# A change to a kernel

A Trainium2 kernel in raw Bass. Each change is traced through the code before it is run; then its result is given, and at the end why.

## The inputs

From the reference program:

~~~python
kernel_name = 'mk_decoder_postln_d1_seqx_r4_81af96'
~~~

The reference program's inputs, by name, type and shape:

~~~text
x: float32 [4, 512, 512]
ctx_2048: float32 [4, 512, 512]
L0_attn_W_K: float32 [16, 128, 512]
L0_attn_W_Q: float32 [16, 128, 512]
L0_attn_W_V: float32 [16, 128, 512]
L0_attn_W_O: float32 [512, 2048]
L0_xattn_gamma: float32 []
L0_ffn_W_g: float32 [2048, 512]
L0_ffn_W_u: float32 [2048, 512]
L0_ffn_W_d: float32 [512, 2048]
~~~

## The kernel

This version passes the check below. Parts that the changes do not touch are left out, as marked.

~~~python
import math
from contextlib import ExitStack
from dataclasses import dataclass
import numpy as np
import concourse.bass as bass
from concourse import mybir
F32 = mybir.dt.float32
F32R = mybir.dt.float32r
BF16 = mybir.dt.bfloat16
ALU = mybir.AluOpType
ACT = mybir.ActivationFunctionType
AX = mybir.AxisListType
P = 128
B, S, D = 4, 512, 512
H, DH = 16, 128
XH, XD = 8, 64
HID = 2048
NT = S // P
NC = D // P
NHT = HID // P
SPLIT = ((0, 0), (0, 1), (1, 0))
SCALE = 1.0 / math.sqrt(DH)
XSCALE = 1.0 / math.sqrt(XD)
# ... lines 24 to 29 left out
class Norm:
    def __init__(self, ctx, nc, name):
# ... lines 32 to 36 left out
        sem = lambda n: ctx.enter_context(nc.semaphore(f"{name}_{n}"))
# ... lines 38 to 42 left out
def wait_apart(eng, k, sem, value):
    if not isinstance(value, int):
        if eng.engine not in k.wait_value:
            k.wait_value[eng.engine] = eng.alloc_register("wait_value")
        eng.reg_mov(k.wait_value[eng.engine], value)
        value = k.wait_value[eng.engine]
    eng.wait_ge(k.ready, 1)
    eng.wait_ge(sem, value)
def start_at_one(nc, k, *sems):
    for sem in sems:
        nc.vector.memset(k.unused[:, k.started:k.started + 1], 0.0).then_inc(sem, 1)
        k.started += 1
class Plan:
# ... lines 56 to 58 left out
        self.slab = ctx.enter_context(nc.sbuf_tensor("plan", [P, kib * self.K // 4], F32))
        self.base = nc.sbuf_base - kib * self.K
    def at(self, name, kib, shape, dt=F32):
        return self.nc.alloc_sbuf_tensor_at(name, shape, dt, offset=self.base + kib * self.K)
# ... lines 63 to 69 left out
class ContextRows:
    def __init__(self, ctx, nc, context, gamma):
        sb = lambda n, shape: ctx.enter_context(nc.sbuf_tensor(n, shape, F32))
        sem = lambda n: ctx.enter_context(nc.semaphore(n))
        self.context, self.gamma_in = context, gamma
        self.tiles = context.rearrange("b (t p) d -> p (b t) d", p=P)
        self.kept = nc.dram_tensor("context_halves", (B, S, 2, D), F32).ap()
        self.kept_tiles = self.kept.rearrange("b (t p) k d -> p (b t) k d", p=P)
# ... lines 78 to 98 stand in the diff
        wait_apart(pool, k, self.split_hi, n + 1)
        nc.gpsimd.tensor_tensor(halves[:, 1, :], raw, halves[:, 0, :].bitcast(F32), ALU.subtract).then_inc(self.split_done, 1)
# ... lines 101 to 110 stand in the diff
    def __init__(self, ctx, nc):
        sem = lambda n: ctx.enter_context(nc.semaphore(n))
        self.gu = [nc.dram_tensor(f"sign_{n}_kept", (P, NC, HID), BF16).ap() for n in ("g", "u")]
        self.d = nc.dram_tensor("sign_d_kept", (P, NHT * D), F32).ap()
        self.kept, self.loaded = sem("signs_kept"), sem("signs_loaded")
    def make_room(self, plan):
        self.gT, self.uT = [plan.at(f"w{n}T", 76 + 16 * i, [P, NC, HID], BF16) for i, n in enumerate("gu")]
# ... lines 118 to 121 left out
def norm_stats(nc, dve, k, norm, tiles, eps, n, first=False):
# ... lines 123 to 125 left out
        last = nc.vector.bn_stats(norm.stats[:, t, :], x)
    last.then_inc(norm.stats_done, 1)
    norm_var(nc, dve, k, norm, eps, n)
def norm_var(nc, dve, k, norm, eps, n):
    wait_apart(dve, k, norm.stats_done, n + 1)
    for t in range(NT):
        last = nc.vector.bn_aggr(norm.mv[:, t, :], norm.stats[:, t, :])
    last.then_inc(norm.aggr_done, 1)
    dve.wait_ge(norm.aggr_done, n + 1)
    nc.vector.tensor_scalar(norm.var[:], norm.mv[:, :, 1], eps, None, ALU.add).then_inc(norm.var_ready, 1)
def norm_apply(nc, dve, norm, tiles, outs, n, each=False):
    dve.wait_ge(norm.rstd_ready, n + 1)
    for t, x in enumerate(tiles):
        last = nc.vector.tensor_scalar(outs[t], x, norm.mv[:, t, 0:1], norm.rstd[:, t:t + 1],
                                       ALU.subtract, ALU.mult)
# ... lines 141 to 145 left out
    last = nc.vector.bn_stats(norm.stats[:, t, :], x)
# ... lines 147 to 151 left out
    last = nc.vector.tensor_scalar(out, x, norm.mv[:, t, 0:1], norm.rstd[:, t:t + 1], ALU.subtract, ALU.mult)
# ... lines 153 to 159 left out
def attention(nc, ctx, plan, banks, x_in, wk, wq, wv, wo, wg, wu, wd, acc, signs, rows, k, norm, cross):
    x_v = x_in.rearrange("b (t p) d -> p (b t) d", p=P)
    E, R = 4, 32
# ... lines 163 to 167 left out
    s_at = [sum(P * (u + 1) for u in range(t)) for t in range(NT)]
# ... lines 169 to 171 left out
    SLAB = PCOLS + VCOLS
# ... lines 173 to 175 left out
    sem = lambda n: ctx.enter_context(nc.semaphore(n))
    halves_of = lambda n, kib, step, shape: [plan.at(f"{n}_{p}", kib + step * i, shape, F32R) for i, p in enumerate(("hi", "lo"))]
    raw = dict(zip(("wk", "wq", "wv", "wo"), rows.nat))
# ... lines 179 to 185 stand in the diff
    turned = plan.at("turned", 105, [P, E, SLAB])
    placed = [plan.at("placed", 112, [P, E, SLAB]), plan.at("placed_last", 76, [P, E, SLAB])]
    f_turned = plan.at("f_turned", 119, [P, D])
    sign_gu = [plan.at(f"sign_{n}", 121 + i, [P, NC, P], BF16) for i, n in enumerate("gu")]
    sign_d = plan.at("sign_d", 123, [P, D])
    halves = plan.at("ctx_halves", 125, [P, 2, D], F32R)
# ... lines 192 to 197 stand in the diff
    scratch = [nc.dram_tensor(f"turned_scratch{i}", (P, E, SLAB), F32).ap() for i in range(2)]
    k_bank, q_bank, v_bank, z_bank = banks[0:4]
    s_bank = banks[4:8]
    FIRST = ITEMS - B
    Z_BANK = (z_bank, k_bank, z_bank, k_bank)
    X_BANK = {t: s_bank[t] if t < NT else (z_bank, s_bank[0], z_bank, s_bank[1])[t % NT] for t in range(B * NT)}
    x_loaded = [sem(f"x_loaded{t}") for t in range(B * NT)]
    w_loaded = {n: sem(f"{n}_loaded") for n in raw}
    w_turn = {n: sem(f"{n}_turn_done") for n in raw}
    w_hi = {n: sem(f"{n}_hi") for n in raw}
    w_lo = {n: sem(f"{n}_lo") for n in raw}
    f_loaded = {n: sem(f"{n}_loaded") for n in ("wg", "wu", "wd")}
    f_turn, signed, signs_kept = sem("ffn_turned"), sem("ffn_signed"), signs.kept
    xt_full, xt_hi, xt_lo = sem("xt_full"), sem("xt_hi"), sem("xt_lo")
    k_full, k_hi, k_lo = sem("k_full"), sem("k_hi"), sem("k_lo")
# ... lines 213 to 218 stand in the diff
    z_full, z_hi, z_lo = sem("z_full"), sem("z_hi"), sem("z_lo")
    o_full, o_added = sem("o_full"), sem("o_added")
# ... lines 221 to 229 left out
    def load_output(eng, h):
        for e in range(E):
            eng.dma_start(raw["wo"][e * R:(e + 1) * R, :].rearrange("s (g r) -> s g r", r=R),
                          wo[:, bass.ds(h * DH + e * R, R)].rearrange("(g s) r -> s g r", s=R)).then_inc(w_loaded["wo"], 16)
# ... lines 234 to 243 left out
    def sync(sp):
        def exchange(i, par, loads=None, landing=0):
# ... lines 246 to 250 left out
            if landing:
                sp.wait_ge(w_lo["wo"], H)
# ... lines 253 to 256 left out
            for c in range(E):
                sp.dma_start(placed[landing][c * R:(c + 1) * R, :, :],
                             scratch[par][:, c, :].rearrange("(a r) x -> r a x", a=E)).then_inc(landed, 16)
# ... lines 260 to 270 left out
        for name, w in (("wk", wk), ("wq", wq), ("wv", wv)):
            sp.wait_ge(w_turn[name], 1)
# ... lines 273 to 278 stand in the diff
            wait_apart(sp, k, signed, h * 3 + (m + 2))
            if m < 2:
                sp.dma_start(signs.gu[m][:, :, bass.ds(h * P, P)], sign_gu[m][:]).then_inc(signs_kept, 16)
# ... lines 282 to 296 stand in the diff
                load_projection(sp, "wk", wk, h + 2)
                load_projection(sp, "wq", wq, h + 2)
            if b == 2:
                wait_apart(sp, k, f_turn, h * 3 + 2)
                load_down(sp, h)
                if more:
                    wait_apart(sp, k, w_turn["wv"], h + 2)
                    load_projection(sp, "wv", wv, h + 2)
# ... lines 305 to 320 stand in the diff
        for b in range(B):
            step(H - 2, b, False)
        loads(H - 1, 0, False)
        exchange(FIRST + 2, 0, lambda: loads(H - 1, 1, False), landing=1)
        loads(H - 1, 2, False)
        exchange(FIRST + 3, 1)
        keep_signs(H - 1, 0)
# ... lines 328 to 335 stand in the diff
        cross.begin_sync(sp)
        rows.keep_halves(sp, halves, k, H - 1)
        sp.wait_ge(o_added, H * B * NT)
# ... lines 339 to 346 left out
    def gpsimd(pool):
        def weight_lo(name, n):
            pool.wait_ge(w_hi[name], n)
            tmp, out = weight_views(name, 1)
            hi = weight_views(name, 0)[1]
            nc.gpsimd.tensor_tensor(out, tmp, hi.bitcast(F32), ALU.subtract).then_inc(w_lo[name], 1)
        def halves_lo(i, par, landing=0):
            pool.wait_ge(pv_hi, i * 2 + 1)
            nc.gpsimd.tensor_tensor(v[par][1][:], landed_values(landing), v[par][0][:].bitcast(F32), ALU.subtract).then_inc(v_lo, 1)
            pool.wait_ge(pv_hi, i * 2 + 2)
            nc.gpsimd.tensor_tensor(pT[par][1][:], landed_probs(landing), pT[par][0][:].bitcast(F32), ALU.subtract).then_inc(p_lo, 1)
# ... lines 358 to 361 left out
        def step(h, b):
            if b == 0:
                weight_lo("wk", h + 2)
                weight_lo("wo", h + 1)
            if b == 1:
                weight_lo("wv", h + 2)
# ... lines 368 to 387 stand in the diff
            w = wT[name]
            n = 0
            for wp, xp in SPLIT:
# ... lines 391 to 393 left out
                for c in range(NC):
                    n += 1
                    last = nc.tensor.matmul(bank[:], w[wp][:, c * P:(c + 1) * P], xT[xp][:, c, b * S:(b + 1) * S],
# ... lines 397 to 403 stand in the diff
                last.then_inc(scores_full, 1)
        def values_product(i, b, bank):
            if not isinstance(i, int):
                pe.wait_ge(z_lo, i + 1)
            elif i > FIRST + 1:
                pe.wait_ge(z_lo, i)
            else:
                pe.wait_ge(z_lo, FIRST + 1)
# ... lines 412 to 421 left out
            last_mm.then_inc(z_full, 1)
        def output_product(i, second=0):
            pe.wait_ge(z_lo, i + 2)
# ... lines 425 to 428 left out
                    last_mm = nc.tensor.matmul(s_bank[t][:], zT[second][zp][:, t * P:(t + 1) * P], wT["wo"][wp][:],
                                               start=(n == 0), stop=(n == 2))
# ... lines 431 to 455 left out
        def step(h, b):
# ... lines 457 to 473 left out
            if new:
                pe.wait_ge(w_lo["wv"], h + 2)
# ... lines 476 to 493 left out
        pe.wait_ge(w_lo["wo"], H)
        values_product(FIRST, 0, Z_BANK[0])
        values_product(FIRST + 1, 1, Z_BANK[1])
        pe.wait_ge(logits_ready, ITEMS * NT)
        output_product(FIRST, 0)
# ... lines 499 to 509 stand in the diff
        output_product(FIRST + 3, 1)
        for unit in range(3, 8):
            cross.scores(pe, unit)
        pe.wait_ge(o_added, H * B * NT)
        cross.begin_tensor(pe)
    def scalar(act):
        def hi(out, bank, done):
            nc.scalar.copy(out, bank[:]).then_inc(done, 1)
        def weight_hi(name, n):
            act.wait_ge(w_turn[name], n)
            tmp, out = weight_views(name, 0)
            nc.scalar.copy(out, tmp).then_inc(w_hi[name], 1)
        def exps(i, par):
            for t in range(NT):
                cols = slice(s_at[t], s_at[t] + (t + 1) * P)
                act.wait_ge(logits_ready, i * NT + (t + 1))
                nc.scalar.activation(probs[:, cols], probs[:, cols], ACT.Exp, bias=low[:, par, t:t + 1], scale=-1.0,
                                     accum_out=total[:, par, t:t + 1]).then_inc(exp_done, 1)
        def halves_hi(i, par, landing=0):
            act.wait_ge(landed, i * (16 * E) + 16 * E)
            nc.scalar.copy(v[par][0][:], landed_values(landing)).then_inc(pv_hi, 1)
            nc.scalar.copy(pT[par][0][:], landed_probs(landing)).then_inc(pv_hi, 1)
        def sign(h, m):
            act.wait_ge(f_turn, h * 3 + (m + 2))
# ... lines 534 to 588 left out
        def z_hi_of(b):
            act.wait_ge(z_full, FIRST + b + 1)
# ... lines 591 to 602 left out
        z_hi_of(1)
        sign(H - 1, 1)
# ... lines 605 to 615 stand in the diff
        def lo(parts, bank, hi_done, n, done):
            dve.wait_ge(hi_done, n)
            nc.vector.tensor_tensor(parts[1][:], bank[:], parts[0][:].bitcast(F32), ALU.subtract).then_inc(done, 1)
# ... lines 619 to 622 left out
        def turn_weight(name, n):
# ... lines 624 to 626 left out
            nc.vector.transpose(*turn_views(w_turned[name][:], raw[name][:], name != "wo")).then_inc(w_turn[name], 1)
        def turn_ffn(name, h, m):
            dve.wait_ge(signed, h * 3 + m + 1)
            dve.wait_ge(f_loaded[name], h * (16 * E) + 16 * E)
            nc.vector.transpose(*turn_views(f_turned[:], raw_ffn[:, m % 2, :], m < 2)).then_inc(f_turn, 1)
        def rows_of_scores(i, par):
# ... lines 633 to 641 stand in the diff
                dve.wait_ge(exp_done, i * NT + (t + 1))
                at = s_at[t] + j * P
# ... lines 644 to 649 left out
        def turn_v(i, par):
            dve.wait_ge(v_full, i + 1)
            if not isinstance(i, int) or i > 0:
                dve.wait_ge(written, i * 16)
# ... lines 654 to 660 stand in the diff
                if n == 2:
                    turn_weight("wk", 1)
                if n == 4:
                    turn_weight("wv", 1)
# ... lines 665 to 668 left out
                nc.vector.tensor_tensor(xT[1][:, :, cols], X_BANK[n][:].rearrange("p (c n) -> p c n", n=P),
                                        xT[0][:, :, cols].bitcast(F32), ALU.subtract).then_inc(xt_lo, 1)
# ... lines 671 to 682 left out
        def add_outputs(i, b):
# ... lines 684 to 686 left out
            for t in range(NT):
                dve.wait_ge(o_full, i * NT + (t + 1))
                nc.vector.scalar_tensor_tensor(out=acc[:, b * NT + t, :], in0=s_bank[t][:], scalar=recip[:, b, t:t + 1],
                                               in1=acc[:, b * NT + t, :], op0=ALU.mult, op1=ALU.add).then_inc(o_added, 1)
        def step(h, b):
            i = h * B + b
            if b < 3:
                turn_weight(("wk", "wv", "wo")[b], h + 2)
            turn_probs(i + 2, b % 2)
            lo(kT, k_bank, k_hi, i + AHEAD + 1, k_lo)
# ... lines 697 to 708 stand in the diff
            for b in range(B):
                step(h, b)
        def z_lo_of(b):
            lo(zT[b % 2], Z_BANK[b], z_hi, FIRST + b + 1, z_lo)
# ... lines 713 to 723 left out
        turn_ffn("wd", H - 1, 2)
        dve.wait_ge(o_added, (FIRST + 1) * NT)
# ... lines 726 to 736 stand in the diff
        z_lo_of(3)
        for unit in range(3):
            cross.row_max(dve, unit)
# ... lines 740 to 743 left out
class CrossBegin:
    cp: object
    begin_sync: object
# ... lines 747 to 759 stand in the diff
@dataclass
class CrossEnd:
    exp_done: object
    scored: int
    pt_full: object
    z_scaled: object
    z_added: object
    pairs: int
    item_turned: object
# ... lines 769 to 781 stand in the diff
    z_gamma = plan.at("z_gamma", 147, [P, D])
    x_parts = source.pair
# ... lines 784 to 786 left out
    z_bank, score_bank, pt_bank = [bank[0], bank[3]], bank[1:3], bank[4:8]
    zeroed, applied = sem("x_zeroed"), sem("norm1_applied")
# ... lines 789 to 795 stand in the diff
    z_full, z_scaled, z_added = sem("xz_full"), sem("xz_scaled"), sem("xz_added")
    BEGIN_BANKS = (bank[1], bank[2], bank[3], bank[0])
    def bank_of(v):
# ... lines 799 to 804 stand in the diff
        return 0 <= n < limit
    def values_follow(b, h):
# ... lines 807 to 814 stand in the diff
        return b + 2 < B
    def tile_of(b, t):
# ... lines 817 to 823 left out
    def load_queries(sp, b, h):
        rows = slice(h % 2 * XD, (h % 2 + 1) * XD)
        if h % 2 == 0:
            wait_apart(sp, k, x_lo, b * PAIRS + h // 2)
# ... lines 828 to 837 stand in the diff
            load_queries(sp, 0, h)
    def sync(sp):
        def step(b, h):
            m = b * XH + h
            if exists(m + 4, ITEMS):
                nb, nh = ahead(b, h, 4)
                wait_apart(sp, k, scores_full, m * NT + 3 * NT)
                load_item(sp, nb, nh)
                load_queries(sp, nb, nh)
            if is_item(b, h, B - 2, 0):
# ... lines 848 to 860 stand in the diff
        nc.vector.tensor_scalar(tile, tile, norm1.mv[:, t, 0:1], norm1.rstd[:, t:t + 1], ALU.subtract, ALU.mult).then_inc(applied, 1)
    def queries_lo(pool, b, pair):
        wait_apart(pool, k, x_hi, b * PAIRS + pair)
        nc.gpsimd.tensor_tensor(x_parts[:, 1, :].bitcast(F32R), tile_of(b, pair), x_parts[:, 0, :], ALU.subtract).then_inc(x_lo, 1)
    def normalise(pool, m, q):
        wait_apart(pool, k, recip_ready, m + 1)
        for t in range(NT):
            nc.gpsimd.tensor_scalar(probs[q][:, t, :], probs[q][:, t, :], recip[:, q, t:t + 1], 1.0,
                                    ALU.mult, ALU.mult).then_inc(probs_ready, 1)
    def begin_gpsimd(pool):
# ... lines 871 to 875 left out
    def gpsimd(pool):
# ... lines 877 to 887 left out
        def step(b, h):
# ... lines 889 to 896 left out
            if pair_ends(b, h):
                wait_apart(pool, k, z_scaled, b * PAIRS + (h // 2 + 3))
                tile = tile_of(b, h // 2)
                nc.gpsimd.tensor_tensor(tile, z_gamma[:], tile, ALU.add).then_inc(z_added, 1)
            if normalises(b) and h == XH - 1:
                norm_gpsimd(nc, pool, norm1, k.minus_half, b + 2)
# ... lines 903 to 918 stand in the diff
        elif v >= 4:
            pe.wait_ge(exp_done, v - 3)
        if t == 0:
            pe.wait_ge(source.halves_loaded[h % 2], b * (32 * PAIRS) + 32 * (h // 2 + 1))
            if v < 2 * NT:
                pe.wait_ge(first_lo, h + 1)
            else:
                pe.wait_ge(xs_loaded[h % 2], b * (32 * PAIRS) + 32 * (h // 2))
        for p in range(2):
            last = nc.tensor.matmul(bank_of(v)[:], xs[h % 2][:, t * P:(t + 1) * P], cp[h % 2][:, p, :],
# ... lines 929 to 936 stand in the diff
            pe.wait_ge(probs_ready, u + NT)
        for t in range(NT):
            lt = nc.tensor.transpose(pt_bank[jt][:, t * P:(t + 1) * P], probs[q][:, t, jt * P:(jt + 1) * P], k.ident[:])
        lt.then_inc(pt_full, 1)
    def begin_tensor(pe):
# ... lines 942 to 948 stand in the diff
            m = b * XH + h
            par, pair = h % 2, h // 2
            for j in range(NT):
                u = m * NT + j
# ... lines 953 to 987 stand in the diff
            rows = slice(h * XD, (h + 1) * XD)
            nc.scalar.copy(xs[h][rows, :], acc[rows, 0, :]).then_inc(first_hi, 1)
    def queries_hi(act, b, pair):
        if b * PAIRS + pair > 1:
            for i in range(2):
                act.wait_ge(xs_loaded[i], 32 * (b * PAIRS + pair - 1))
        act.wait_ge(applied, b * NT + pair)
        nc.scalar.copy(x_parts[:, 0, :].bitcast(F32R), tile_of(b, pair)).then_inc(x_hi, 1)
# ... lines 996 to 999 left out
    def turned_hi(act, u, jt):
        act.wait_ge(pt_full, u + 1)
        nc.scalar.copy(pT[0][:, jt, :], pt_bank[jt][:]).then_inc(pt_hi, 1)
    def begin_scalar(act):
        for v in range(S_AHEAD - 1):
            exp_tile(act, v, v // NT, v % NT)
            if v == 2:
                queries_hi(act, 0, 1)
# ... lines 1008 to 1014 stand in the diff
            for j in range(NT):
                u = m * NT + j
                if u + S_AHEAD - 1 == UNITS:
                    nc.scalar.activation(k.unused[:, 14:15], k.ones[:, 0:1], ACT.Silu)
                if exists(u + S_AHEAD - 1, UNITS):
                    exp_tile(act, u + S_AHEAD - 1, (h + (j + S_AHEAD - 1) // NT) % 4, (j + S_AHEAD - 1) % NT)
                if exists(u + PT_AHEAD, UNITS):
                    turned_hi(act, u + PT_AHEAD, (j + PT_AHEAD) % NT)
# ... lines 1023 to 1041 stand in the diff
        nc.vector.tensor_scalar(tile, tile, norm1.mv[:, 0, 0:1], norm1.rstd[:, 0:1], ALU.subtract, ALU.mult).then_inc(first_applied, 1)
        for h in range(2):
            rows = slice(h * XD, (h + 1) * XD)
            other = slice((1 - h) * XD, (2 - h) * XD)
            dve.wait_ge(first_hi, h + 1)
            nc.vector.scalar_tensor_tensor(out=xs[h][other, :], in0=acc[rows, 0, :], scalar=1.0, in1=xs[h][rows, :].bitcast(F32),
                                           op0=ALU.mult, op1=ALU.subtract).then_inc(first_lo, 1)
    def tile_max(dve, v, q, t):
        dve.wait_ge(scores_full, v + 1)
        nc.vector.tensor_reduce(negmax[:, q, t:t + 1], bank_of(v)[:], AX.X, ALU.max, negate=True).then_inc(max_ready, 1)
    def row_max(dve, v):
        tile_max(dve, v, v // NT, v % NT)
    def turned_lo(dve, u, jt):
        dve.wait_ge(pt_hi, u + 1)
        nc.vector.tensor_tensor(pT[1][:, jt, :], pt_bank[jt][:], pT[0][:, jt, :].bitcast(F32), ALU.subtract).then_inc(pt_lo, 1)
# ... lines 1057 to 1062 left out
        last = nc.vector.bn_stats(norm1.stats[:, t, :], tile_of(b, t))
        if t == NT - 1:
            last.then_inc(norm1.stats_done, 1)
    def begin_vector(dve):
        start_at_one(nc, k, z_scaled, z_scaled, z_added)
        for v in range(3, S_AHEAD):
# ... lines 1069 to 1079 left out
            if v == 7:
                norm1_stats(dve, 1, 2)
                norm1_stats(dve, 1, 3)
# ... lines 1083 to 1088 stand in the diff
                if u in NORM1_STATS:
                    norm1_stats(dve, b + 2, NORM1_STATS.index(u))
                if u == NORM1_VAR:
                    norm_var(nc, dve, k, norm1, LN_EPS, b + 2)
            quantise_beside(dve, b * XH + u // NT - QUANT_FROM, u % NT)
        def quantise_beside(dve, i, j):
            if i == 0 and j == 0:
                dve.wait_ge(z_added, PAIRS + 1)
                dve.wait_ge(signs.kept, H * 48 + 1)
                dve.wait_ge(source.halves_kept, H * 16)
# ... lines 1099 to 1116 left out
        def step(b, h):
            m = b * XH + h
            for j in range(NT):
# ... lines 1120 to 1124 left out
                if j == 2 and exists(m + 2, ITEMS):
                    reciprocals(dve, m + 2, (h + 2) % 4)
                if j == 1 and h < NT and exists(b + 1, B):
# ... lines 1128 to 1142 stand in the diff
    E, R = 4, 32
    def __init__(self, ctx, nc, plan, acc, k, norm2, norm_q):
        sb = lambda n, shape, dt=F32: ctx.enter_context(nc.sbuf_tensor(n, shape, dt))
        sem = lambda n: ctx.enter_context(nc.semaphore(n))
# ... lines 1147 to 1149 left out
        self.turned = plan.at("x_turned", 116, [P, self.E, NC, NT, self.R], BF16)
# ... lines 1151 to 1205 left out
        last = self.nc.vector.tensor_reduce(self.amax[:, t:t + 1], self.xhat[:, t, :], AX.X, ALU.max, apply_absolute_value=True)
# ... lines 1207 to 1221 left out
        last = self.nc.vector.tensor_scalar(self.scaled[:, t, :], self.xhat[:, t, :], self.per_unit[:, t:t + 1], ROUND,
                                            ALU.mult, ALU.add)
# ... lines 1224 to 1228 left out
        last = self.nc.vector.tensor_scalar(self.xq[:, t, :], self.scaled[:, t, :], ROUND, 127.0, ALU.subtract, ALU.min)
# ... lines 1230 to 1237 left out
        last = self.nc.vector.transpose(self.turned[:, :, :, t, :].rearrange("p g c r -> p c g r"),
                                        self.xq[:, t, :].rearrange("p (g r c) -> p c g r", g=self.E, c=NC))
# ... lines 1240 to 1254 left out
def ffn(nc, ctx, plan, bank, acc, signs, out, quant, k, norm3, end):
    out_v = out.rearrange("b (t p) d -> p (b t) d", p=P)
    gT, uT = signs.gT, signs.uT
    E, R = quant.E, quant.R
# ... lines 1259 to 1261 left out
    sem = lambda n: ctx.enter_context(nc.semaphore(n))
# ... lines 1263 to 1389 left out
    def vector(dve):
# ... lines 1391 to 1396 left out
        def add_outputs(b):
            tiles = quant.tiles_of(b)
# ... lines 1399 to 1448 left out
        def norm3_beside(b, t):
            tiles = quant.tiles_of(b)
# ... lines 1451 to 1481 left out
        self.ident = sb("ident", [P, P])
        self.ones = sb("ones", [P, P])
        self.mask = sb("mask", [P, S])
# ... lines 1485 to 1492 left out
        last = nc.gpsimd.memset(x[:], value)
# ... lines 1494 to 1500 left out
def decoder_layer(nc, x, context, wk, wq, wv, wo, gamma, wg, wu, wd, out):
    with ExitStack() as ctx:
        acc = ctx.enter_context(nc.sbuf_tensor("acc", [P, B * NT, D], F32))
        k = Constants(ctx, nc)
        norms = [Norm(ctx, nc, n) for n in ("norm1", "norm2", "normq", "norm3")]
        signs = Signs(ctx, nc)
        rows = ContextRows(ctx, nc, context, gamma)
        plan = Plan(ctx, nc, 159)
        signs.make_room(plan)
        quant = Quantiser(ctx, nc, plan, acc, k, norms[1], norms[2])
        bank = [ctx.enter_context(nc.psum_tensor(f"bank{i}", [P, 512], F32)) for i in range(8)]
        cross, begin, end = cross_attention(nc, ctx, plan, bank, acc, rows, norms[0], quant, signs, k)
        self_attention = attention(nc, ctx, plan, bank, x, wk, wq, wv, wo, wg, wu, wd, acc, signs, rows, k, norms[0], begin)
        feed_forward = ffn(nc, ctx, plan, bank, acc, signs, out, quant, k, norms[3], end)
# ... lines 1515 to 1557 left out
~~~

## The check

Each version is built for the chip and then run in the instruction-level simulator with its race detector on. The run must end, and the outputs must be finite and agree with the reference within bounds. A version can fail by a data race, a semaphore race, a deadlock, NaN or inf, wrong values, a read of memory that it has not written, or a refusal by the build. The simulator fills memory that was never written with NaN and refuses most reads of bytes that still belong to an earlier tile.

## Change 1, to the kernel above

~~~diff
--- before.py
+++ after.py
@@ -78,21 +78,24 @@
         self.nat = [sb(f"rows{t}", [P, D]) for t in range(NT)]
         self.pair = sb("rows_pair", [P, 2, D])
         self.gamma = sb("gamma", [P, 1])
-        self.nat_loaded = [sem(f"ctx_loaded{t}") for t in range(NT)]
+        self.values = nc.dram_tensor("context_turned", (B * NT, P, NC, 2, NT * 32), F32).ap()
+        self.turned_done, self.turned_kept = sem("ctx_turned"), sem("ctx_turned_kept")
+        self.values_loaded = [sem(f"ctx_values_loaded{t}") for t in range(NT)]
         self.split_loaded = sem("ctx_split_loaded")
         self.scaled, self.split_hi, self.split_done = sem("ctx_scaled"), sem("ctx_hi"), sem("ctx_split")
         self.halves_kept = sem("ctx_halves_kept")
         self.halves_loaded = [sem(f"ctx_halves_loaded{i}") for i in range(2)]
         self.gamma_loaded = sem("gamma_loaded")
-    def load_tile(self, sp, b, t):
-        sp.dma_start(self.nat[t][:], self.tiles[:, bass.ds(b * NT + t, 1), :].rearrange("p o d -> p (o d)")).then_inc(self.nat_loaded[t], 16)
     def load_split_tile(self, sp, n):
-        sp.dma_start(self.pair[:, 1, :], self.tiles[:, bass.ds(n, 1), :].rearrange("p o d -> p (o d)")).then_inc(self.split_loaded, 16)
+        for side in range(2):
+            sp.dma_start(self.pair[side * XD:(side + 1) * XD, 1, :],
+                         self.tiles[(1 - side) * XD:(2 - side) * XD, bass.ds(n, 1), :].rearrange("p o d -> p (o d)")).then_inc(self.split_loaded, 16)
     def split(self, nc, pool, halves, k, n):
         raw = self.pair[:, 1, :]
         if not isinstance(n, int) or n > 0:
             pool.wait_ge(self.halves_kept, n * 16)
-        wait_apart(pool, k, self.split_loaded, n * 16 + 16)
+        wait_apart(pool, k, self.split_loaded, n * 32 + 32)
+        wait_apart(pool, k, self.turned_done, n * 2 + 1)
         nc.gpsimd.tensor_scalar(raw, raw, XSCALE, 1.0, ALU.mult, ALU.mult).then_inc(self.scaled, 1)
         wait_apart(pool, k, self.scaled, n + 1)
         nc.gpsimd.tensor_scalar(halves[:, 0, :], raw, 1.0, 1.0, ALU.mult, ALU.mult).then_inc(self.split_hi, 1)
@@ -101,10 +104,27 @@
     def keep_halves(self, sp, halves, k, n):
         wait_apart(sp, k, self.split_done, n + 2)
         sp.dma_start(self.kept_tiles[:, bass.ds(n, 1), :, :].rearrange("p o k d -> p (o k) d"), halves[:].bitcast(F32)).then_inc(self.halves_kept, 16)
+    def turn_half(self, nc, dve, turned, halves, k, n, part):
+        if part == 0:
+            wait_apart(dve, k, self.split_done, n + 2)
+        wait_apart(dve, k, self.turned_kept, n * 32 + (16 * part + 1))
+        nc.vector.transpose(turned[:].rearrange("p c r j -> p j c r"),
+                            halves[:, part, :].bitcast(F32).rearrange("p (j c r) -> p j c r", j=NT, c=NC)).then_inc(self.turned_done, 1)
+    def keep_turned(self, sp, turned, k, n, part):
+        wait_apart(sp, k, self.turned_done, n * 2 + (part + 2))
+        sp.dma_start(self.values[bass.ds(n, 1), :, :, part, :].rearrange("o p c x -> p (o c) x"),
+                     turned[:].rearrange("p c r j -> p c (r j)")).then_inc(self.turned_kept, 16)
+    def load_values(self, sp, val, b, pair):
+        n = b * NT + pair
+        sp.wait_ge(self.turned_kept, (n + 1) * 32 + 1)
+        for c in range(NC):
+            for part in range(2):
+                sp.dma_start(val[c * 32:(c + 1) * 32, pair, part, 2:6].bitcast(F32).rearrange("s a r j -> s a (r j)"),
+                             self.values[n, :, c, part, :].rearrange("(a s) x -> s a x", s=32)).then_inc(self.values_loaded[pair], 16)
     def load_halves(self, sp, cp, b, h):
         for side in range(2):
             sp.dma_start(cp[h % 2][side * XD:(side + 1) * XD, :, :].bitcast(F32),
-                         self.kept[bass.ds(b, 1), h * XD:(h + 1) * XD, :, :].rearrange("o r k d -> (o r) k d")).then_inc(self.halves_loaded[h % 2], 16)
+                         self.kept[bass.ds(b, 1), (h ^ 1) * XD:((h ^ 1) + 1) * XD, :, :].rearrange("o r k d -> (o r) k d")).then_inc(self.halves_loaded[h % 2], 16)
     def load_gamma(self, sp):
         sp.dma_start(self.gamma[:], self.gamma_in[None, :].to_broadcast([P, 1])).then_inc(self.gamma_loaded, 16)
 class Signs:
@@ -179,7 +199,8 @@
     xT = halves_of("xT", 0, 32, [P, NC, B * S])
     wT = {n: halves_of(f"{n}T", kib, 2, [P, D]) for n, kib in (("wk", 64), ("wq", 68), ("wv", 72), ("wo", 84))}
     w_turned = {n: plan.at(f"{n}_turned", 76 + 2 * i, [P, D]) for i, n in enumerate(raw)}
-    kT = halves_of("kT", 88, 2, [P, S])
+    kT_both = plan.at("kT", 88, [P, 2, S], F32R)
+    kT = [kT_both[:, i, :] for i in range(2)]
     qT = halves_of("qT", 92, 2, [P, S])
     zT = [halves_of("zT", 96, 2, [P, S]), halves_of("zT_last", 88, 2, [P, S])]
     probs = plan.at("probs", 100, [P, NPAIR])
@@ -192,6 +213,7 @@
     pT = [halves_of(f"pT{i}", 129 + 10 * i, 5, [P, E, PCOLS]) for i in range(2)]
     v = [halves_of(f"v{i}", 149 + 4 * i, 2, [P, NT, E, R]) for i in range(2)]
     raw_ffn = rows.pair
+    ctx_turned = plan.at("ctx_turned_block", 157, [P, NC, R, NT])
     low = sb("neg_max", [P, B, NT])
     total = sb("prob_sum", [P, B, NT])
     recip = sb("prob_recip", [P, B, NT])
@@ -213,6 +235,7 @@
     q_full, q_hi, q_lo = sem("q_full"), sem("q_hi"), sem("q_lo")
     v_full, v_turn = sem("v_full"), sem("v_turned")
     scores_full, logits_ready, exp_done = sem("scores_full"), sem("logits_ready"), sem("exp_done")
+    masked = sem("first_masked")
     p_turn, written, landed = sem("probs_turned"), sem("turned_written"), sem("turned_landed")
     recip_ready = sem("recip_ready")
     pv_hi, p_lo, v_lo = sem("probs_values_hi"), sem("probs_lo"), sem("values_lo")
@@ -273,6 +296,7 @@
             load_projection(sp, name, w, 1)
         sp.wait_ge(w_turn["wo"], 1)
         load_output(sp, 1)
+        rows.load_split_tile(sp, 0)
         exchange(0, 0)
         exchange(1, 1)
         def keep_signs(h, m):
@@ -282,15 +306,11 @@
             else:
                 sp.dma_start(signs.d[:, bass.ds(h * D, D)], sign_d[:]).then_inc(signs_kept, 16)
         def loads(h, b, more):
-            if not more:
-                for name in {1: ("wk", "wq"), 2: ("wv",), 3: ("wo",)}.get(b, ()) if h < H - 1 else ():
-                    sp.wait_ge(w_turn[name], H)
-                    rows.load_tile(sp, 0, tuple(raw).index(name))
             if b == 0:
                 wait_apart(sp, k, f_turn, h * 3 + 1)
                 load_gate_up(sp, "wg", h)
             if b == 1:
-                wait_apart(sp, k, rows.split_done, h + 1)
+                wait_apart(sp, k, rows.split_done, h + 2)
                 load_gate_up(sp, "wu", h)
             if b == 1 and more:
                 wait_apart(sp, k, w_turn["wq"], h + 2)
@@ -305,16 +325,19 @@
             if b == 3:
                 keep_signs(h, 0)
                 wait_apart(sp, k, f_turn, h * 3 + 3)
-                rows.load_split_tile(sp, h)
+                rows.load_split_tile(sp, h + 1)
                 if more:
                     wait_apart(sp, k, w_turn["wo"], h + 2)
                     load_output(sp, h + 2)
         def step(h, b, more):
             exchange(h * B + b + 2, b % 2, lambda: loads(h, b, more))
+            if b == 2:
+                rows.keep_halves(sp, halves, k, h)
+                rows.keep_turned(sp, ctx_turned, k, h, 0)
             if b == 3:
                 keep_signs(h, 1)
                 keep_signs(h, 2)
-                rows.keep_halves(sp, halves, k, h)
+                rows.keep_turned(sp, ctx_turned, k, h, 1)
         with sp.Fori(0, H - 2) as h:
             for b in range(B):
                 step(h, b, True)
@@ -328,8 +351,7 @@
         sp.wait_ge(v_full, ITEMS)
         for item in range(2):
             rows.load_halves(sp, cross.cp, 0, item)
-        sp.wait_ge(f_turn, (H - 1) * 3 + 3)
-        rows.load_split_tile(sp, H - 1)
+        cross.first_values(sp)
         for m in (1, 2):
             keep_signs(H - 1, m)
         rows.load_gamma(sp)
@@ -368,20 +390,18 @@
             halves_lo(h * B + b + 1, (b + 1) % 2)
             if b == 0:
                 weight_lo("wq", h + 2)
-            if b == 3:
                 rows.split(nc, pool, halves, k, h)
         with pool.Fori(0, H - 1) as h:
             for b in range(B):
                 step(h, b)
         weight_lo("wo", H)
+        rows.split(nc, pool, halves, k, H - 1)
         halves_lo(FIRST + 1, 1)
         pool.wait_ge(v_full, ITEMS)
         cross.clear_values(pool)
         halves_lo(FIRST + 2, 0, 1)
         norm_gpsimd(nc, pool, norm, k.minus_half, 0)
         halves_lo(FIRST + 3, 1)
-        rows.split(nc, pool, halves, k, H - 1)
-        pool.wait_ge(rows.split_done, H + 1)
         cross.begin_gpsimd(pool)
     def tensor(pe):
         def project(name, b, bank, full, first=False):
@@ -397,7 +417,10 @@
                                             start=(n == 1), stop=(n == 3 * NC))
             last.then_inc(full, 1)
         def scores():
-            for t in range(NT):
+            nc.tensor.matmul(s_bank[0][:, 0:2 * P].rearrange("p (k n) -> p k n", k=2), qT[0][:, 0:P], kT_both[:, :, 0:P],
+                             start=True, stop=False)
+            nc.tensor.matmul(s_bank[0][:, 0:P], qT[1][:, 0:P], kT[0][:, 0:P], start=False, stop=True).then_inc(scores_full, 1)
+            for t in range(1, NT):
                 for n, (qp, kp) in enumerate(SPLIT):
                     last = nc.tensor.matmul(s_bank[t][:, 0:(t + 1) * P], qT[qp][:, t * P:(t + 1) * P],
                                             kT[kp][:, 0:(t + 1) * P], start=(n == 0), stop=(n == 2))
@@ -499,11 +522,7 @@
         output_product(FIRST + 1, 1)
         pe.wait_ge(v_turn, ITEMS)
         values_product(FIRST + 2, 2, Z_BANK[2])
-        for pair in range(2):
-            cross.transpose_values(pe, pair)
         output_product(FIRST + 2, 0)
-        for pair in range(2, 4):
-            cross.transpose_values(pe, pair)
         values_product(FIRST + 3, 3, Z_BANK[3])
         for unit in range(3):
             cross.scores(pe, unit)
@@ -605,11 +624,7 @@
         sign(H - 1, 2)
         z_hi_of(2)
         halves_hi(FIRST + 3, 1)
-        for pair in range(2):
-            cross.values_hi(act, pair)
         cross.first_queries_hi(act)
-        for pair in range(2, 4):
-            cross.values_hi(act, pair)
         z_hi_of(3)
         cross.begin_scalar(act)
     def vector(dve):
@@ -633,9 +648,14 @@
             for t in range(NT):
                 wait_apart(dve, k, scores_full, i * NT + (t + 1))
                 n = (t + 1) * P
+                rest = k.mask[:, S - n:S]
+                if t == 0:
+                    rest = probs[:, s_at[0]:s_at[0] + P]
+                    nc.vector.tensor_tensor(rest, s_bank[0][:, P:2 * P], k.mask[:, S - P:S], ALU.add).then_inc(masked, 1)
+                    wait_apart(dve, k, masked, i + 1)
                 nc.vector.tensor_tensor_reduce(
                     out=probs[:, s_at[t]:s_at[t] + n], in0=s_bank[t][:, 0:n],
-                    in1=k.mask[:, S - n:S], scale=-SCALE, scalar=3.0e38, op0=ALU.add, op1=ALU.min,
+                    in1=rest, scale=-SCALE, scalar=3.0e38, op0=ALU.add, op1=ALU.min,
                     accum_out=low[:, par, t:t + 1]).then_inc(logits_ready, 1)
         def turn_probs(i, par):
             for t, j, n in TURNS:
@@ -654,7 +674,7 @@
             nc.vector.transpose(turned[:, :, PCOLS:SLAB].rearrange("p c (j s) -> p j c s", j=NT),
                                 v_bank[:].rearrange("p (j c r) -> p j c r", c=E, r=R)).then_inc(v_turn, 1)
         dve.wait_ge(k.ready, 1)
-        start_at_one(nc, k, z_lo, signed, signs_kept, f_turn, rows.split_done)
+        start_at_one(nc, k, z_lo, signed, signs_kept, f_turn, rows.split_done, rows.turned_done, rows.turned_kept)
         for name in BEGIN:
             what, n = name[0], int(name[1:])
             if what == "x":
@@ -697,12 +717,16 @@
             lo(zT[0], z_bank, z_hi, i + 1, z_lo)
             if b == 0:
                 turn_weight("wq", h + 2)
+            if b == 2:
+                rows.turn_half(nc, dve, ctx_turned, halves, k, h, 0)
             if b == 3:
                 turn_ffn("wd", h, 2)
             lo(qT, q_bank, q_hi, i + AHEAD + 1, q_lo)
             add_outputs(i, b)
             if b in (1, 2):
                 turn_ffn(("wg", "wu")[b - 1], h, b - 1)
+            if b == 3:
+                rows.turn_half(nc, dve, ctx_turned, halves, k, h, 1)
             turn_v(i + AHEAD, (b + 1) % 2)
             rows_of_scores(i + AHEAD, (b + AHEAD) % B)
         with dve.Fori(0, H - 1) as h:
@@ -726,11 +750,7 @@
         norm_stats(nc, dve, k, norm, norm_tiles(acc, 0), LN_EPS, 0, first=True)
         add_outputs(FIRST + 1, 1)
         z_lo_of(2)
-        for pair in range(2):
-            cross.values_lo(dve, pair)
         cross.first_queries_lo(dve)
-        for pair in range(2, 4):
-            cross.values_lo(dve, pair)
         for t in range(1, NT):
             cross.apply_norm(dve, 0, t)
         add_outputs(FIRST + 2, 2)
@@ -747,13 +767,11 @@
     clear_values: object
     apply_norm: object
     begin_gpsimd: object
-    transpose_values: object
+    first_values: object
     scores: object
     begin_tensor: object
-    values_hi: object
     first_queries_hi: object
     begin_scalar: object
-    values_lo: object
     first_queries_lo: object
     row_max: object
     begin_vector: object
@@ -769,13 +787,14 @@
 def cross_attention(nc, ctx, plan, bank, acc, source, norm1, quant, signs, k):
     S_AHEAD, PT_AHEAD = 10, NT - 2
     NORM1_STATS, NORM1_VAR = (17, 21, 25, 29), 30
-    nat, nat_loaded = source.nat, source.nat_loaded
     ITEMS, UNITS = B * XH, B * XH * NT
     PAIRS = XH // 2
     sb = lambda n, shape, dt=F32: ctx.enter_context(nc.sbuf_tensor(n, shape, dt))
     sem = lambda n: ctx.enter_context(nc.semaphore(n))
     probs = [plan.at(f"xprobs{i}", 8 * i, [P, NT, S]) for i in range(4)]
-    val = [plan.at(f"val_{p}", 32 + 16 * i, [P, NT, PAIRS, 4, XD], F32R) for i, p in enumerate(("hi", "lo"))]
+    val = plan.at("values", 32, [P, PAIRS, 2, 8, 32, NT], F32R)
+    ctx_turned = plan.at("ctx_turned_last", 157, [P, NC, 32, NT])
+    ctx_halves = plan.at("ctx_halves_last", 125, [P, 2, D], F32R)
     cp = [plan.at(f"cp{i}", 64 + 4 * i, [P, 2, D], F32R) for i in range(2)]
     xs = [plan.at(f"xs{i}", 72 + 2 * i, [P, D], F32R) for i in range(2)]
     pT = [plan.at(f"xpT_{p}", 131 + 8 * i, [P, NT, S], F32R) for i, p in enumerate(("hi", "lo"))]
@@ -789,7 +808,7 @@
     first_applied, first_hi, first_lo = sem("norm1_first"), sem("xn_first_hi"), sem("xn_first_lo")
     x_hi, x_lo = sem("xn_hi"), sem("xn_lo")
     xs_loaded = [sem(f"xs_loaded{i}") for i in range(2)]
-    vt_full, vt_hi, vt_lo = sem("xvt_full"), sem("xvt_hi"), sem("xvt_lo")
+    gamma_scaled = sem("gamma_scaled")
     scores_full, max_ready, exp_done = sem("xscores_full"), sem("xmax_ready"), sem("xexp_done")
     recip_ready, probs_ready = sem("xrecip_ready"), sem("xprobs_ready")
     pt_full, pt_hi, pt_lo = sem("xpt_full"), sem("xpt_hi"), sem("xpt_lo")
@@ -799,6 +818,7 @@
         return BEGIN_BANKS[v % 4] if v < S_AHEAD else score_bank[v % 2]
     def ahead(b, h, d):
         return b + (h + d) // XH, (h + d) % XH
+    LAST_TURN = (2, 4)
     QUANT_FROM = XH + 1
     N2_POW, N2_APPLY, NQ_STATS, NQ_POW, NQ_APPLY, AMAX, ROUNDED, TURN = 1, 2, 4, 7, 8, 10, 14, 18
     def exists(n, limit):
@@ -807,8 +827,6 @@
         return h % 2 == 1 and exists(b + 1, B)
     def pair_ends(b, h):
         return h % 2 == 1 and exists(b * XH + h, ITEMS - 1)
-    def value_bank(b, pair):
-        return score_bank[pair % 2] if b < 0 else pt_bank[NT - 1]
     def is_item(b, h, *item):
         return (b, h) == item
     def normalises(b):
@@ -828,10 +846,11 @@
         for part in range(2):
             sp.dma_start(xs[h % 2][part * XD:(part + 1) * XD, :].bitcast(F32),
                          x_parts[rows, part, :]).then_inc(xs_loaded[h % 2], 16)
+    def first_values(sp):
+        source.load_values(sp, val, 0, 0)
     def begin_sync(sp):
-        for t in range(NT):
-            sp.wait_ge(vt_full, t + 1)
-            source.load_tile(sp, 1, t)
+        for pair in range(1, PAIRS):
+            source.load_values(sp, val, 0, pair)
         for h in (2, 3):
             sp.wait_ge(scores_full, (h - 1) * NT)
             load_item(sp, 0, h)
@@ -848,13 +867,15 @@
                 sp.wait_ge(signs.kept, H * 48 + 1)
             if b == B - 2:
                 signs.load_part(sp, h)
-            if h % 2 == 1 and exists(b + 2, B):
-                sp.wait_ge(vt_full, (b + 1) * PAIRS + (h // 2 + 1))
-                source.load_tile(sp, b + 2, h // 2)
+            if b == 0 and h in LAST_TURN:
+                source.keep_turned(sp, ctx_turned, k, B * NT - 1, LAST_TURN.index(h))
+            if values_follow(b, h):
+                sp.wait_ge(z_full, b * PAIRS + (h // 2 + 1))
+                source.load_values(sp, val, b + 1, h // 2)
         batches(sp, step)
     def clear_values(pool):
-        for p in range(2):
-            last = nc.gpsimd.memset(val[p][:, :, :, 1:3, :].bitcast(F32), 0.0)
+        for slots in (slice(0, 2), slice(6, 8)):
+            last = nc.gpsimd.memset(val[:, :, :, slots].bitcast(F32).rearrange("p v k a r j -> p (v k) (a r j)"), 0.0)
         last.then_inc(zeroed, 1)
     def apply_norm(dve, b, t):
         tile = tile_of(b, t)
@@ -903,16 +924,6 @@
                 pool.wait_ge(norm1.rstd_ready, b + 3)
             quantise_beside(pool, m - QUANT_FROM)
         batches(pool, step)
-    def transpose_pair(pe, b, pair):
-        to = value_bank(b, pair)[:]
-        pe.wait_ge(nat_loaded[pair], b * 16 + 32)
-        for j in range(NT):
-            last = nc.tensor.transpose(to[:, j * P:(j + 1) * P], nat[pair][:, j * P:(j + 1) * P], k.ident[:])
-        last.then_inc(vt_full, 1)
-    def transpose_values(pe, pair):
-        if pair >= 2:
-            pe.wait_ge(vt_lo, pair - 1)
-        transpose_pair(pe, -1, pair)
     def scores_tile(pe, b, h, t, v):
         if v >= S_AHEAD:
             pe.wait_ge(exp_done, v - 1)
@@ -929,8 +940,6 @@
                                     start=(p == 0), stop=(p == 1))
         last.then_inc(scores_full, 1)
     def scores(pe, v):
-        if v < 2:
-            pe.wait_ge(vt_lo, v + 3)
         scores_tile(pe, 0, v // NT, v % NT, v)
     def turn_probs(pe, u, jt, q):
         if jt == 0:
@@ -942,7 +951,6 @@
         for u in range(PT_AHEAD):
             turn_probs(pe, u, u, 0)
             scores(pe, S_AHEAD - PT_AHEAD + u)
-        pe.wait_ge(vt_lo, PAIRS)
         pe.wait_ge(zeroed, 1)
     def tensor(pe):
         def step(b, h):
@@ -953,35 +961,21 @@
                 if exists(u + PT_AHEAD, UNITS):
                     nh = ahead(b, h, (j + PT_AHEAD) // NT)[1]
                     jt = (j + PT_AHEAD) % NT
-                    if jt == NT - 1 and par == 0:
-                        if values_follow(b, 1) or h == 0:
-                            pe.wait_ge(vt_lo, (b + 1) * PAIRS + pair)
                     turn_probs(pe, u + PT_AHEAD, jt, nh % 4)
                 if exists(u + S_AHEAD, UNITS):
                     nb, nh = ahead(b, h, (j + S_AHEAD) // NT)
                     scores_tile(pe, nb, nh, (j + S_AHEAD) % NT, u + S_AHEAD)
                 if j == 0 and par == 0:
                     pe.wait_ge(z_scaled, b * PAIRS + (pair + 1))
-                    pe.wait_ge(vt_lo, b * PAIRS + (pair + 1))
+                    pe.wait_ge(source.values_loaded[pair], (b + 1) * (32 * NC))
                 pe.wait_ge(pt_lo, u + 1)
                 for n, (vp, pp) in enumerate(SPLIT):
-                    lt = nc.tensor.matmul(z_bank[pair % 2][:], val[vp][:, j, pair, 2 * par:2 * par + 2, :].rearrange("p a d -> p (a d)"),
+                    lt = nc.tensor.matmul(z_bank[pair % 2][:], val[:, pair, vp, 4 - 4 * par:8 - 4 * par, :, j].rearrange("p a r -> p (a r)"),
                                           pT[pp][:, j, :], start=(par == 0 and j == 0 and n == 0),
                                           stop=(par == 1 and j == NT - 1 and n == 2))
                 if par == 1 and j == NT - 1:
                     lt.then_inc(z_full, 1)
-                if j == NT - 1 and values_follow(b, h):
-                    transpose_pair(pe, b, pair)
         batches(pe, step)
-    def values_of(x, pair):
-        return x[:, :, pair, 0:4:3, :]
-    def transposed(b, pair):
-        return value_bank(b, pair)[:].rearrange("p (a c d) -> p a c d", a=NT, c=2)
-    def pair_hi(act, b, pair):
-        act.wait_ge(vt_full, (b + 1) * PAIRS + (pair + 1))
-        nc.scalar.copy(values_of(val[0], pair), transposed(b, pair)).then_inc(vt_hi, 1)
-    def values_hi(act, pair):
-        pair_hi(act, -1, pair)
     def first_queries_hi(act):
         act.wait_ge(first_applied, 1)
         for h in range(2):
@@ -1008,7 +1002,7 @@
             u = v - (S_AHEAD - 1 - PT_AHEAD)
             if u >= 0:
                 turned_hi(act, u, u)
-        act.wait_ge(source.gamma_loaded, 16)
+        act.wait_ge(gamma_scaled, 1)
     def scalar(act):
         def step(b, h):
             m = b * XH + h
@@ -1023,19 +1017,11 @@
                 if j == 0 and h % 2 == 0 and exists(m + 4, ITEMS):
                     nb, nh = ahead(b, h, 4)
                     queries_hi(act, nb, nh // 2)
-            if values_follow(b, h):
-                pair_hi(act, b, h // 2)
             if pair_ends(b, h):
                 act.wait_ge(z_full, b * PAIRS + (h // 2 + 1))
                 act.wait_ge(z_added, b * PAIRS + (h // 2 + 1))
                 nc.scalar.activation(z_gamma[:], z_bank[h // 2 % 2][:], ACT.Copy, scale=source.gamma[:, 0:1]).then_inc(z_scaled, 1)
         batches(act, step)
-    def pair_lo(dve, b, pair):
-        dve.wait_ge(vt_hi, (b + 1) * PAIRS + (pair + 1))
-        nc.vector.tensor_tensor(values_of(val[1], pair), transposed(b, pair), values_of(val[0], pair).bitcast(F32),
-                                ALU.subtract).then_inc(vt_lo, 1)
-    def values_lo(dve, pair):
-        pair_lo(dve, -1, pair)
     def first_queries_lo(dve):
         dve.wait_ge(norm1.rstd_ready, 1)
         tile = acc[:, 0, :]
@@ -1083,6 +1069,7 @@
             if v == S_AHEAD - 1:
                 norm_var(nc, dve, k, norm1, LN_EPS, 1)
         dve.wait_ge(source.gamma_loaded, 16)
+        nc.vector.tensor_scalar(source.gamma[:], source.gamma[:], 1.0 / XSCALE, None, ALU.mult).then_inc(gamma_scaled, 1)
     def vector(dve):
         def beside(b, u):
             if normalises(b):
@@ -1128,15 +1115,16 @@
                     dve.wait_ge(norm1.rstd_ready, b + 2)
                     apply_norm(dve, b + 1, h)
                 beside(b, h * NT + j)
-            if values_follow(b, h):
-                pair_lo(dve, b, h // 2)
+            if b == 0 and h in LAST_TURN:
+                source.turn_half(nc, dve, ctx_turned, ctx_halves, k, B * NT - 1, LAST_TURN.index(h))
         batches(dve, step)
         dve.wait_ge(z_full, B * PAIRS)
+        dve.wait_ge(gamma_scaled, 1)
         tile = acc[:, B * NT - 1, :]
         nc.vector.scalar_tensor_tensor(out=tile, in0=z_bank[(PAIRS - 1) % 2][:], scalar=source.gamma[:, 0:1], in1=tile,
                                        op0=ALU.mult, op1=ALU.add).then_inc(z_added, 1)
-    begin = CrossBegin(cp, begin_sync, clear_values, apply_norm, begin_gpsimd, transpose_values, scores, begin_tensor,
-                       values_hi, first_queries_hi, begin_scalar, values_lo, first_queries_lo, row_max, begin_vector)
+    begin = CrossBegin(cp, begin_sync, clear_values, apply_norm, begin_gpsimd, first_values, scores, begin_tensor,
+                       first_queries_hi, begin_scalar, first_queries_lo, row_max, begin_vector)
     end = CrossEnd(exp_done, UNITS, pt_full, z_scaled, z_added, B * PAIRS, lambda h: ((B - 1) * XH + h + 1) * NT)
     return Programs(sync, gpsimd, tensor, scalar, vector), begin, end
 class Quantiser:
~~~

### Trace

1. Hunks in order.
   - ContextRows: DRAM `values`; semaphores `turned_done`, `turned_kept`, `values_loaded[4]`. `load_split_tile` becomes two DMAs with swapped 64-row sides; `split` waits `n*32+32` and `turned_done`.
   - New `turn_half`, `keep_turned`, `load_values`; `load_halves` reads `h ^ 1`.
   - Attention: `kT_both`, `ctx_turned` at 157, semaphore `masked`.
   - Sync: split tile 0 loaded early, tile `h+1` at b=3, keeps at b=2 and b=3, nat loads removed.
   - Pool: `split` moves to b=0, and its last call after the loop.
   - Tensor: a combined first score matmul; value transposes removed there, in scalar and in vector.
   - Vector: `rest`/`masked`, `turn_half`, two more `start_at_one`.
   - Cross: one `val`, 32 KiB at 32; gamma scaled by 1/XSCALE; all `vt_*` waits removed; the last turn at b=0, h=2 and 4.

2. Row order. Partition p of `pair[:,1]` holds context row p^64 of its tile, and `kept` stores it at row p. For h=0, `load_halves` reads rows 64..127 of `kept`, which are context rows 0..63; for h=1 it reads rows 0..63, which are context rows 64..127. Scores keep their operands.

3. Value layout. The transpose works on 32×32 blocks, so `turned[a*32+s, c, r, j] = halves[a*32+r, part, j*128+c*32+s]`. `load_values` places this at `val[c*32+s, pair, part, 2+a, r, j]`. The partition is then the key within tile j, matching `pT[:, j, :]`. For par=0 slots 4..7 are taken: slots 4,5 are partitions 64..127 (context rows 0..63), and 6,7 are zero. For par=1 slots 0,1 are zero and 2,3 are context rows 64..127. Output rows 0..63 and 64..127 are right. In the stationary view a steps 128 and r steps 4, so it is 128 columns of stride 4.

4. Scale. Values carry XSCALE = 1/8 and gamma is multiplied by 8, exactly. Scalar waits `gamma_scaled` at the end of `begin_scalar`, before any `z_gamma`; vector waits it before the last add. Closed.

5. First score tile. `start=True` clears the bank's bits and writes columns 0..255: hi·hi in 0..127, hi·lo in 128..255. The second matmul, `start=False`, adds lo·hi to 0..127, where the bits are set. The Trainium skill's PSUM page says accumulation follows these bits and `last_mm` has no effect, so on a chip the missing stop on 128..255 is harmless. Vector writes `rest` = hi·lo + mask, waits `masked >= i+1`, then adds the other half in place. Each instruction has one PSUM input. `logits_ready` follows both bank reads, so tensor's reuse is ordered. `kT` halves stay at 88 and 90.

6. Is `pair[:,1]` safe, being also the wu buffer? Trip h=0: tile 0 arrives in the prelude; pool splits it at b=0, taking `split_done` from 1 to 2; sync loads wu at b=1 after `split_done >= 2`. The wu turn brings `f_turn` to 3, and sync waits 3 before loading tile 1. Middle h=7: waits 9, then 24. Last: tile 15 is loaded in `step(14, 3)`, pool splits it after its loop, and wu for H-1 waits 17. Loads are one prelude plus h=0..14, sixteen in all. Closed.

7. Removed pool wait `split_done >= H+1`, and sync's `f_turn` wait. Can `queries_lo` overwrite `pair[:,1]` before wu of H-1 is turned? `queries_lo` waits `x_hi`; scalar issues that after `sign(H-1, 1)`, which waits `f_turn` for that very turn. Ordered.

8. `halves` and `turned` reuse. `split(n)` waits `halves_kept n*16` and `turned_done 2n+1`, both turns of n-1. `turn_half(n,0)` waits `split_done n+2` and `turned_kept 32n+1`; part 1 waits `32n+17`. `keep_turned` waits `2n+2` and `2n+3`. With both semaphores started at 1, n=0 gives 1, 2, 17, 3; n=7 gives `turned_kept` 225 and 241; n=15 gives 481 and 497, with done 32 and 33. Only one keep is in flight, so partial DMA increments cannot satisfy another wait.

9. Deadlock inside the loop? Vector step(h,2) needs split(h), done by pool in step(h,0), which needs turn(h-1,1) and keeps from sync step(h-1,2). Sync step(h,2) does its exchange and then waits turn(h,0); vector reaches that turn from work fed by earlier exchanges. Vector step(h,3) needs keep(h,0), already issued. Pool's `split(H-1)` needs `halves_kept` 240, `split_loaded` 512 and `turned_done` 31, all supplied by trip 14. No cycle.

10. Last tile. Vector turns n=15 at cross items 2 and 4; sync keeps them in the same items. Part 1 needs 497, issued in sync step(0,2). `load_values` of n=15 comes at b=2, h=7. `ctx_halves_last` is never written by that name, but `plan.at("ctx_halves", 125, ...)` has the same offset and shape, written by pool before `split_done` 17. Those bytes are initialised. Vector's quantising waits `halves_kept H*16` and comes after both turns on its queue. Whether Quantiser occupies 157..159 lies in left-out lines.

11. `val` ownership. xT's low half fills 32..64. Sync loads after `v_full >= ITEMS`, the condition pool uses for clearing; DMA takes slots 2..5, pool 0,1 and 6,7. The eight DMAs give 128 = `32 * NC`, and tensor waits `(b+1)*128` and `zeroed`. Reload for b+1 waits `z_full b*PAIRS+pair+1`, after the last read. Sync blocks there in item m, while tensor needs at most item m+3, loaded in sync step m-1. No cycle.

12. Bank hazards after removing `vt_lo`. Units 0,1,2 use bank 1 (q), bank 2 (v) and bank 3 (z). Tensor has waited `v_turn ITEMS`; `output_product(FIRST+2, 0)` waits `z_lo` for bank 3; the last q scores needed the q halves, though that wait is left out. Unit 3 on bank 0 follows `output_product(FIRST+3, 1)`. For `pt_bank[3]`, unit u+2 reuses the bank of u-2, whose `pt_lo` tensor already waited. In step u=0 the score v=10 waits `exp_done` 9, which frees bank 0 from v=7 before z accumulates.

13. Small items. `CrossBegin` fields and arguments match, thirteen each. `exists` is a plain integer test, so cross `b` is an int and `self.values[n, ...]` a static index. `ctx_turned` is 2 KiB, 157..159, inside 159 and above `v` ending at 157. `start_at_one` uses ten columns in the printed calls, below the Silu column 14.

14. Weighing. No printed line gives a certain fault. The riskiest new access is the shared `pair[:,1]`, closed by `wait_apart(sp, k, rows.split_done, h + 2)` with the `f_turn` wait before the next tile. What remains is overlap at 157 with unseen quantiser buffers, which could be a data race. The forecast is a pass.

Verdict before the run: it passes the check (chance of passing: 75 in 100).

### Result

The version read memory that it had not written, or went out of bounds.

~~~text
RuntimeError: Attempt to read data for sbuf tensor ctx_halves_last_65 (id: 56) accessed memory that's potentially conflicting with
  - ctx_halves_102 (line 62, 
~~~

## Trying a fix

The refused read is of `ctx_halves_last` (suffix 65, id 56); the owner of the bytes is `ctx_halves` (suffix 102). Line 62 is the allocation inside `Plan.at`; the message is cut after it. The change gave KiB 125 to 129 a second tensor in `cross_attention`. Pool's `split` writes only `halves`, which attention placed as `ctx_halves`; the vector `turn_half` for tile `B * NT - 1`, at items 2 and 4, reads `ctx_halves_last`, which nothing writes. The `split_done` wait of 17 orders the data but does not change whose bytes they are. The repair must make writer and reader name one tensor. `cross_attention` is called first, so placing it there and passing it through the shared `source`/`rows` object serves both. `ctx_turned_last` is wholly written by each turn before its keep reads it, and needs no such change.

~~~diff
--- before.py
+++ after.py
@@ -210,5 +210,5 @@
     sign_gu = [plan.at(f"sign_{n}", 121 + i, [P, NC, P], BF16) for i, n in enumerate("gu")]
     sign_d = plan.at("sign_d", 123, [P, D])
-    halves = plan.at("ctx_halves", 125, [P, 2, D], F32R)
+    halves = rows.halves
     pT = [halves_of(f"pT{i}", 129 + 10 * i, 5, [P, E, PCOLS]) for i in range(2)]
     v = [halves_of(f"v{i}", 149 + 4 * i, 2, [P, NT, E, R]) for i in range(2)]
@@ -795,5 +795,5 @@
     val = plan.at("values", 32, [P, PAIRS, 2, 8, 32, NT], F32R)
     ctx_turned = plan.at("ctx_turned_last", 157, [P, NC, 32, NT])
-    ctx_halves = plan.at("ctx_halves_last", 125, [P, 2, D], F32R)
+    ctx_halves = source.halves = plan.at("ctx_halves", 125, [P, 2, D], F32R)
     cp = [plan.at(f"cp{i}", 64 + 4 * i, [P, 2, D], F32R) for i in range(2)]
     xs = [plan.at(f"xs{i}", 72 + 2 * i, [P, D], F32R) for i in range(2)]
~~~

Pool's writes and the last two turns now use one tensor at the same offset and shape, so the ownership refusal should go. No space, wait or count changes. The attribute is set before `attention` reads it. What remains is what the refusal may have hidden: the later value reloads, the final keeps and reuse of 157 to 159 by tensors in left-out lines. Every printed count there agrees, so a pass is likely. Chance of passing: 80 in 100.

The patched version passed the check.

The pass confirms the shared tensor. The patch quiets only the check: offset, shape, waits and instructions are unchanged, no overlap or part of the change is given up, and no other place needs mending by the printed code. One detail of the cause is false: `split` also writes `raw`, which is `self.pair[:, 1, :]`, and not `halves` alone. The patched version was not run on a chip.

## Why change 1 failed

The rule is the check's own: it refuses most reads of bytes that still belong to an earlier tile, and it goes by tensor, not by address. Before the change these lines kept it, because attention wrote and kept the halves through a single name.

By the code a chip would read the right bytes, since the semaphores order the last split before its turn. The Trainium skill's page "GPSIMD Engine Reference" says that a completed write has landed in SBUF.

The trace in hindsight. Step 10 went wrong. It reached the deciding place: "`ctx_halves_last` is never written by that name, but `plan.at("ctx_halves", 125, ...)` has the same offset and shape". From that it concluded "Those bytes are initialised." It assumed that equal addresses make equal tiles, although the text of the check refuses such a read and both `plan.at` calls are printed. The overlay of `val` on xT differs: its bytes are written under the new name before they are read.

Step 14 is false where it says "No printed line gives a certain fault": the two `plan.at` calls and the read in `turn_half` are printed. It then called `pair[:,1]` the riskiest access and closed it, left only unseen buffers at 157 as a remaining risk, and dropped the alias altogether. The overlap at 157 is not what failed, and the patched version keeps both blocks at that offset.

The recounted figures of step 8 for n = 15 hold: `turned_kept` 481 and 497, `turned_done` 32 and 33. So do the 512, 240 and 31 of step 9.

To carry over. When a change carries a buffer from one phase to the next by allocating a second tensor at the same offset, check that the bytes are written under the new name before their first read; this simulator goes by tensor, even where address, shape and semaphores agree.
